# A change to a kernel

A Trainium2 kernel in raw Bass. Each change is traced through the code before it is run; then its result is given, and at the end why.

## The inputs

The reference program's inputs, by name, type and shape:

~~~text
L0_attn_x: float32 [2, 1024, 128]
L0_attn_Wq: float32 [16, 128, 64]
L0_attn_Wk: float32 [16, 128, 64]
L0_attn_Wv: float32 [16, 128, 64]
L0_attn_Wo: float32 [1024, 128]
L0_attn_gamma: float32 [128]
L0_attn_beta: float32 [128]
L0_ffn_shared_w1: float32 [512, 128]
L0_ffn_shared_b1: float32 [512]
L0_ffn_shared_w2: float32 [128, 512]
L0_ffn_shared_b2: float32 [128]
L0_ffn_router_w: float32 [8, 128]
L0_ffn_router_b: float32 [8]
L0_ffn_spec_w1: float32 [8, 512, 128]
L0_ffn_spec_b1: float32 [8, 512]
L0_ffn_spec_w2: float32 [8, 128, 512]
L0_ffn_spec_b2: float32 [8, 128]
~~~

## The kernel

This version passes the check below. Parts that the changes do not touch are left out, as marked.

~~~python
import concourse.bass as bass
from concourse import mybir
from contextlib import ExitStack, contextmanager
def macaron_block_kernel(nc, x, w1s, w1e, w2s, w2e, b1s, b1e, b2s, b2e, rw, rb, wq, wk, wv, wo, gamma, beta, out):
    f32, f16, bf16, i32 = mybir.dt.float32, mybir.dt.float16, mybir.dt.bfloat16, mybir.dt.int32
    ALU, ACT, AX = mybir.AluOpType, mybir.ActivationFunctionType, mybir.AxisListType
    P = 128
    D = x.shape[2]
    NT = x.shape[1]
    S = 1024
    NB = NT * P // S
    QT = S // P
    E = wq.shape[2]
    NH = wq.shape[1]
    NEX = w1e.shape[1] + 1
    NR = NEX - 1
    F = w1e.shape[2]
    FC = F // P
    TB = 4
    NBLK = NT // TB
    BLK = TB * P
    EPS, EPS_Y = 1e-5, 1e-3
    W1_UP = 64.0
    WA_UP = 16.0
    M_UP = 64.0
    B2_UP = 2 * W1_UP * W1_UP
    NEG = -1e30
    SCALE = float(E) ** -0.5
    NHEADS = NB * NH
    VW = E + 1
    PAIRS = NH * E // P
    KCH = [(j, P * j, 512 - P * j) for j in range(4)] + [(j, 512, 512) for j in range(4)] + \
          [(j, P * j, S - P * j) for j in range(4, QT)]
    NCH = len(KCH)
    POFF = [sum(c[2] for c in KCH[:k]) for k in range(NCH)]
    PW = sum(c[2] for c in KCH)
    KIDX = {(j, 0 if q0 < 512 else 1): k for k, (j, q0, n) in enumerate(KCH)}
    DIAG = [k for k, (j, q0, n) in enumerate(KCH) if q0 == P * j]
    by_width = {}
    for ch in [(i, 0, P * (i + 1)) for i in range(4)] + \
            [c for i in range(4, QT) for c in ((i, 0, 512), (i, 512, P * (i + 1) - 512))]:
        by_width.setdefault(ch[2], []).append(ch)
    QCH = [by_width[n].pop() for n in (512, 512, 384, 256, 512, 512, 128, 256, 512, 384, 512, 128)]
    assert len(QCH) == NCH and not any(by_width.values())
    BLOCKS = [(i, j) for i in range(QT) for j in range(i + 1)]
    BPS = len(BLOCKS) // NCH
    POOL_LO = [4, 6]
    MT_SLOT = 6
    PROJ_SLOTS = {0: 0, 3: 1}
    T_SLOTS = {1: 0, 3: 1}
    WO_SLOTS = {5: 0, 7: 1}
    V_SLOT = 10
    COMB_STEP = 0
    CT_STEP = 5
    POST_STAT, POST_NORM, POST_T = 1, 1, 4
    PEEL = 5, 3
    Y_STAT, Y_NORM = 3, 3
    PRE_STEPS = (5, 5), (5, 5)
    PRE_T, ROUTE = 7, 8
    SPLIT_AT = {0: (2,), 1: (3,), 2: (4,), 3: (5, 6), 4: (7, 8)}
    NEWTON = 3
    LAG = 2
    HRING = LAG + 1
    nc.disable_value_cache = True
    @contextmanager
    def kept_addresses():
        nc.disable_value_cache = False
        yield
        nc.disable_value_cache = True
    ctx = ExitStack()
    with ctx:
        def sb(name, shape, dt=f32):
            return ctx.enter_context(nc.sbuf_tensor(name, shape, dt))
        def sem(name):
            return ctx.enter_context(nc.semaphore(name))
        bank = [ctx.enter_context(nc.psum_tensor(f"bank{i}", [P, 512], f32)) for i in range(8)]
        res = sb("res", [P, NT, D])
        acc = sb("acc", [P, NT, D])
        res2, acc2 = (t[:, :, :].rearrange("p t d -> p (t d)") for t in (res, acc))
        xn = sb("xn", [P, TB, D])
        xa = sb("xa", [P, TB, D])
        xT = sb("xT", [P, BLK])
        xh = sb("xh", [P, NT * P], f16)
        xl = sb("xl", [P, NT * P], f16)
        stats = sb("stats", [P, TB, 6])
        mv = sb("mv", [P, TB, 2])
        veps = sb("veps", [P, TB])
        rstd = sb("rstd", [P, TB])
        corr = sb("corr", [P, TB])
        half = sb("half", [P, TB], i32)
        w1h = sb("w1h", [P, NEX * F], f16)
        w1l = sb("w1l", [P, NEX * F], f16)
        w2h = sb("w2h", [P, NEX, FC * D], f16)
        w2l = sb("w2l", [P, NEX, FC * D], f16)
        b1 = sb("b1", [P, NEX * FC])
        b2 = sb("b2", [NEX, D])
        rw_sb = sb("rw_sb", [P, NEX - 1])
        rb_sb = sb("rb_sb", [P, NEX - 1])
        wqk_h = sb("wqk_h", [P, NH * 2 * E], f16)
        wqk_l = sb("wqk_l", [P, NH * 2 * E], f16)
        wqk_h4, wqk_l4 = (w[:, :].rearrange("p (h i e) -> p h i e", i=2, h=NH) for w in (wqk_h, wqk_l))
        wv_h = sb("wv_h", [P, NH * E], f16)
        wv_l = sb("wv_l", [P, NH * E], f16)
        wo_sb = sb("wo_sb", [P, PAIRS, D])
        gam = sb("gam", [P, D])
        bet = sb("bet", [P, D])
        identf = sb("identf", [P, P])
        identh = sb("identh", [P, P], f16)
        identb = sb("identb", [P, P], bf16)
        tri = sb("tri", [P, P], bf16)
        rev = sb("rev", [P, NEX - 1])
        lg = sb("lg", [P, TB, NR])
        lg2 = sb("lg2", [P, TB, NR])
        rk = sb("rk", [P, TB, NR])
        sel = [sb(f"sel{i}", [P, TB, NR]) for i in range(2)]
        top = [sb(f"top{i}", [P, TB]) for i in range(2)]
        wgt = [sb(f"wgt{i}", [P, TB]) for i in range(2)]
        first = sb("first", [P, TB])
        diff = sb("diff", [P, TB])
        tanh = sb("tanh", [P, TB])
        comb = sb("comb", [P, TB, NEX])
        probs = [sb(f"probs{i}", [P, 2 * PW], f16) for i in range(2)]
        ph = [t[:, 0:PW] for t in probs]
        pl = [t[:, PW:2 * PW] for t in probs]
        NRING = 6
        p32 = [sb(f"p32_{i}", [P, 512]) for i in range(NRING)]
        hh = [sb(f"hh{i}", [P, S], f16) for i in range(2)]
        ll = [sb(f"ll{i}", [P, S], f16) for i in range(2)]
        qsks = sb("qsks", [P, 8 * S], f16)
        qs = [qsks[:, i * S:(i + 1) * S] for i in range(4)]
        ks = [qsks[:, (4 + i) * S:(5 + i) * S] for i in range(4)]
        qms = sb("qms", [E + 2, 4 * S], f16)
        qm = [qms[:, i * S:(i + 1) * S] for i in range(4)]
        km = [sb(f"km{i}", [E + 2, S], f16) for i in range(4)]
        vh = [sb(f"vh{i}", [P, QT, VW], f16) for i in range(4)]
        vl = [sb(f"vl{i}", [P, QT, E], f16) for i in range(4)]
        v32 = [sb(f"v32_{i}", [P, QT, E]) for i in range(2)]
        hpair = [sb(f"hpair{i}", [P, QT, 2 * E]) for i in range(NB)]
        hpT = [sb(f"hpT{i}", [P, BLK]) for i in range(2)]
        stage = probs[0][:, :].bitcast(f32)[:, 0:NEX * F]
        hid = [qsks[:, i * FC * BLK:(i + 1) * FC * BLK] for i in range(4)] + \
              [t[:, :, :].rearrange("p t e -> p (t e)").bitcast(f16) for t in hpair]
        hid = [t.rearrange("p (c n) -> p c n", c=FC) for t in hid]
        hidh, hidl = [hid[0], hid[1], hid[4]], [hid[2], hid[3], hid[5]]
        stage2 = [probs[1][:, :].bitcast(f32)[:, e * FC * D:(e + 1) * FC * D] for e in range(NEX)]
        combT = qms[:, :].bitcast(f32)[0:NEX, 0:BLK]
        h32 = [t[:, :] for t in p32] + [t[:, :, :].rearrange("p t e -> p (t e)") for t in v32] + \
              [t[:, :].bitcast(f32) for t in hh + ll]
        mpart = sb("mpart", [P, QT, 2])
        negm = sb("negm", [P, QT])
        mhl = sb("mhl", [P, 2 * QT], f16)
        mrows = sb("mrows", [2 * QT, P], f16)
        rsum = sb("rsum", [P, 2, TB])
        S_BANK, A_BANK, O_BANK, J_BANK, V_BANK = bank[0:2], bank[2:4], bank[4:6], bank[6], bank[7]
        H_BANK, Y_BANK, T_BANK = bank[0:4], bank[4:7], bank[7]
        x_in = [sem(f"x_in{g}") for g in range(NBLK)]
        w1_in = [sem(f"w1_in{e}") for e in range(NEX)]
        w2_in = [sem(f"w2_in{e}") for e in range(NEX)]
        rw_in, b1_in, b2_in, wa_in, wo_in, out_done = (sem(n) for n in
            ("rw_in", "b1_in", "b2_in", "wa_in", "wo_in", "out_done"))
        const_ready, const2_ready, w_hi = sem("const_ready"), sem("const2_ready"), sem("w_hi")
        w1_ready, w2_dve, w2_pool, b2_scaled, wa_ready = (sem(n) for n in
            ("w1_ready", "w2_dve", "w2_pool", "b2_scaled", "wa_ready"))
        pre_step, post_step, y_step, router_step, weight_step = (sem(n) for n in
            ("pre_step", "post_step", "y_step", "router_step", "weight_step"))
        pre_xn, pre_T, pre_xT, pre_xh, pre_xl = (sem(n) for n in ("pre_xn", "pre_T", "pre_xT", "pre_xh", "pre_xl"))
        post_xn, post_T, post_xh, xa_free = (sem(n) for n in ("post_xn", "post_T", "post_xh", "xa_free"))
        beta_added, y_scaled, y_added = sem("beta_added"), sem("y_scaled"), sem("y_added")
        lg_psum, tanh_ready, comb_ready, cT_psum = (sem(n) for n in ("lg_psum", "tanh_ready", "comb_ready", "cT_psum"))
        t_read = sem("t_read")
        h_psum, h32_ready, hidh_ready, hidl_ready, y_psum, acc_ready = (sem(n) for n in
            ("h_psum", "h32_ready", "hidh_ready", "hidl_ready", "y_psum", "acc_ready"))
        v_psum, v_ready = sem("v_psum"), sem("v_ready")
        proj_done, hi_ready, lo_ready, stack_in = sem("proj_done"), sem("hi_ready"), sem("lo_ready"), sem("stack_in")
        ph_ready, pl_ready, pool_lo_ready = sem("ph_ready"), sem("pl_ready"), sem("pool_lo_ready")
        v32_ready, vl_ready = sem("v32_ready"), sem("vl_ready")
        aux_done, max_done, mhl_ready, mT_psum, mrows_ready, mrow_in = (sem(n) for n in
            ("aux_done", "max_done", "mhl_ready", "mT_psum", "mrows_ready", "mrow_in"))
        main_done, exp_done, mask_done, pv_done, norm_done = (sem(n) for n in
            ("main_done", "exp_done", "mask_done", "pv_done", "norm_done"))
        hT_psum, hT_ready, wo_psum, y_ready = sem("hT_psum"), sem("hT_ready"), sem("wo_psum"), sem("y_ready")
        pool_step = sem("pool_step")
        def scnt(per, f, it, c, plus=0):
            n = per * (f * NEX * NBLK + c) + plus
            return n if it is None else it * (per * NEX) + n
        def bcnt(per, f, it, b, plus=0):
            n = per * (f * NBLK + b) + plus
            return n if it is None else it * per + n
        def t_uses(f, it, b, use):
            per = 3 if f else 4
            if use in ("pre", "route"):
                n = (3 + per * (b - 1) if it is not None or b > 0 else 0) + (use == "route")
            elif use == "comb":
                n = 2 + per * b
            else:
                n = 5 + per * b if it is not None or b + 1 < NBLK else 3 + per * b
            n += f * (4 * NBLK)
            return n if it is None else it * per + n
        def block_cols(it, b):
            return slice(b * BLK, (b + 1) * BLK) if it is None else bass.ds(it * BLK + b * BLK, BLK)
        def tile_cols(it, t):
            return slice(t * D, (t + 1) * D) if it is None else bass.ds(it * (TB * D) + t * D, D)
        def run_steps(eng, f, step):
            for s in range(PEEL[f]):
                step(None, s)
            with eng.Fori(0, NBLK - 1) as it:
                for c in range(PEEL[f], PEEL[f] + NEX):
                    step(it, c)
            for s in range(PEEL[f] + NEX * (NBLK - 1), NEX * NBLK):
                step(None, s)
        STAT_STEPS, ROUTER_STEPS, WEIGHT_STEPS = 5 + 3 * NEWTON, 12, 2
        def has_next(it, c):
            return it is not None or c // NEX + 1 < NBLK
        def head_of(it, c):
            return it * 2 + c // 2 if it is not None else c // 2
        def cnt(per, it, c, plus=0):
            return per * c + plus if it is None else it * (4 * per) + (per * c + plus)
        def wait_count(eng, s, v):
            if not isinstance(v, int) or v > 0:
                eng.wait_ge(s, v)
        def pair_cnt(per, it, c, plus=0):
            done = 2 * (c // 4) + (c % 2)
            return per * done + plus if it is None else it * (2 * per) + (per * done + plus)
        def wait_split(eng, it, c, k):
            while k < 0:
                c, k = c - 1, k + NCH
            if k in POOL_LO:
                wait_count(eng, pool_lo_ready, cnt(len(POOL_LO), it, c, POOL_LO.index(k) + 1))
            else:
                before = len([j for j in range(k) if j not in POOL_LO])
                wait_count(eng, pl_ready, cnt(NCH - len(POOL_LO), it, c, before + 1))
        def ends_pair(n, it, c):
            return live(n, it, c) and n % 4 >= 2
        def live(n, it, c):
            return it is not None or 0 <= n < NHEADS
        FIRST = 2
        LAST = FIRST + (NHEADS - 3 - FIRST) // 4 * 4 - 1
        def run_periods(eng, period, before_last=lambda: None):
            for t in range(-3, FIRST):
                period(None, t)
            with eng.Fori(0, (LAST + 1 - FIRST) // 4) as it:
                for c in range(FIRST, FIRST + 4):
                    period(it, c)
            for t in range(LAST + 1, NHEADS + 2):
                if t == NHEADS + 1:
                    before_last()
                period(None, t)
        block = ctx.enter_context(nc.Block())
        @block.sync
        def _(sp):
            def tokens(g):
                sp.dma_start(res[:, TB * g:TB * (g + 1), :], x[:, TB * g:TB * (g + 1), :]).then_inc(x_in[g], 16)
            def weights(e):
                w1, w2 = (w1s, w2s) if e == NR else (w1e[:, e], w2e[:, e])
                sp.dma_start(stage[:, e * F:(e + 1) * F], w1).then_inc(w1_in[e], 16)
                sp.dma_start(stage2[e], w2.rearrange("p c d -> p (c d)")).then_inc(w2_in[e], 16)
            tokens(0)
            sp.dma_start(rw_sb[:, :], rw).then_inc(rw_in, 16)
            sp.dma_start(rb_sb[:, :], rb.partition_broadcast(P)).then_inc(rw_in, 16)
            weights(0)
            sp.dma_start(b1[:, 0:NR * FC], b1e.rearrange("p e f -> p (e f)")).then_inc(b1_in, 16)
            sp.dma_start(b1[:, NR * FC:], b1s).then_inc(b1_in, 16)
            weights(1)
            weights(2)
            tokens(1)
            for e in range(3, NEX):
                weights(e)
            sp.dma_start(b2[0:NR, :], b2e).then_inc(b2_in, 16)
            sp.dma_start(b2[NR:NEX, :], b2s).then_inc(b2_in, 16)
            for g in range(2, NBLK):
                tokens(g)
            sp.dma_start(gam[:, :], gamma.partition_broadcast(P)).then_inc(wo_in, 16)
            sp.dma_start(bet[:, :], beta.partition_broadcast(P)).then_inc(wo_in, 16)
            sp.dma_start(wo_sb[:, :, :], wo).then_inc(wo_in, 16)
            sp.wait_ge(w1_ready, NEX)
            for i, w in enumerate((wq, wk, wv)):
                sp.dma_start(stage[:, i * NH * E:(i + 1) * NH * E], w.rearrange("p h e -> p (h e)")).then_inc(wa_in, 16)
            def period(it, c):
                if live(c + 3, it, c):
                    b, r = (c + 3) % 4, (c + 3) % 2
                    wait_count(sp, main_done, cnt(NCH, it, c, 0))
                    wait_count(sp, stack_in, cnt(16 * 6, it, c, 3 * 16 * 6))
                    sp.wait_ge(hi_ready, cnt(2, it, c, 8))
                    sp.dma_start(qs[b][0:E, :], hh[r][0:E, :]).then_inc(stack_in, 16)
                    sp.dma_start(qm[b][0:E, :], hh[r][0:E, :]).then_inc(stack_in, 16)
                    sp.dma_start(ks[b][0:E, :], hh[r][E:P, :]).then_inc(stack_in, 16)
                    sp.dma_start(ks[b][E:P, :], hh[r][E:P, :]).then_inc(stack_in, 16)
                    sp.wait_ge(lo_ready, cnt(2, it, c, 8))
                    sp.dma_start(qs[b][E:P, :], ll[r][0:E, :]).then_inc(stack_in, 16)
                    sp.dma_start(km[b][0:E, :], ll[r][E:P, :]).then_inc(stack_in, 16)
                if live(c + 1, it, c):
                    sp.wait_ge(mrows_ready, cnt(1, it, c, 2))
                    sp.dma_start(qm[(c + 1) % 4][E:E + 2, :].rearrange("r (i q) -> r i q", i=QT),
                                 mrows[:, :]).then_inc(mrow_in, 16)
            run_periods(sp, period)
            for g in range(NBLK):
                sp.wait_ge(acc_ready, scnt(TB, 1, None, NEX * (g + 1)))
                sp.dma_start(out[:, TB * g:TB * (g + 1), :], res[:, TB * g:TB * (g + 1), :]).then_inc(out_done, 16)
            sp.wait_ge(out_done, 16 * NBLK)
        @block.gpsimd
        def _(pool):
            steps = [0]
            def link(ins):
                steps[0] += 1
                ins.then_inc(pool_step, 1)
                pool.wait_ge(pool_step, steps[0])
            def identity(t):
                link(nc.gpsimd.memset(t[:, :], 0.0))
                return nc.gpsimd.affine_select(out=t[:, :], in_=t[:, :], compare_op=ALU.not_equal, fill=1.0, base=0,
                                               pattern=[[-1, P]], channel_multiplier=1)
            link(identity(identf))
            pool.nop().then_inc(xa_free, 1)
            for e in range(NR):
                link(nc.gpsimd.memset(rev[:, e:e + 1], float(NR - e)))
            nc.gpsimd.memset(comb[:, :, NR:NEX], 0.5 / W1_UP).then_inc(const_ready, 1)
            for e in range(1, NEX):
                pool.wait_ge(w_hi, 2 * e + 2)
                link(nc.gpsimd.tensor_scalar(stage2[e], stage2[e], W1_UP, None, ALU.mult))
                nc.gpsimd.tensor_tensor(w2l[:, e, :], stage2[e], w2h[:, e, :], ALU.subtract).then_inc(w2_pool, 1)
            pool.wait_ge(b2_in, 32)
            nc.gpsimd.tensor_scalar(b2[:, :], b2[:, :], B2_UP, None, ALU.mult).then_inc(b2_scaled, 1)
            link(identity(identh))
            link(identity(identb))
            link(nc.gpsimd.memset(tri[:, :], 0.0))
            link(nc.gpsimd.affine_select(out=tri[:, :], in_=tri[:, :], compare_op=ALU.is_ge, fill=NEG, base=0,
                                         pattern=[[-1, P]], channel_multiplier=1))
            for i in range(4):
                link(nc.gpsimd.memset(km[i][E:E + 2, :], M_UP))
            nc.gpsimd.memset(mpart[:, :, :], -3e38)
            for i in range(3):
                nc.gpsimd.memset(vh[i][:, :, E:VW], 1.0)
            nc.gpsimd.memset(vh[3][:, :, E:VW], 1.0).then_inc(const2_ready, 1)
            pool.wait_ge(wa_in, 48)
            NE = NH * E
            link(nc.gpsimd.tensor_scalar(stage[:, 0:3 * NE], stage[:, 0:3 * NE], WA_UP, None, ALU.mult))
            for i in range(2):
                src = stage[:, i * NE:(i + 1) * NE].rearrange("p (h e) -> p h e", e=E)
                link(nc.gpsimd.tensor_copy(wqk_h4[:, :, i, :], src))
                nc.gpsimd.tensor_tensor(wqk_l4[:, :, i, :], src, wqk_h4[:, :, i, :], ALU.subtract).then_inc(wa_ready, 1)
            link(nc.gpsimd.tensor_copy(wv_h[:, :], stage[:, 2 * NE:3 * NE]))
            nc.gpsimd.tensor_tensor(wv_l[:, :], stage[:, 2 * NE:3 * NE], wv_h[:, :], ALU.subtract).then_inc(wa_ready, 1)
            pool.wait_ge(wo_in, 48)
            for g in range(NBLK):
                pool.wait_ge(post_xn, TB * (g + 1))
                nc.gpsimd.tensor_copy(acc[:, TB * g:TB * (g + 1), :], xa[:, :, :]).then_inc(xa_free, 1)
                rv = res[:, TB * g:TB * (g + 1), :]
                nc.gpsimd.tensor_tensor(rv, rv, bet[:, :].unsqueeze(1).to_broadcast([P, TB, D]),
                                        ALU.add).then_inc(beta_added, 1)
            def period(it, c):
                if live(c, it, c):
                    for k in sorted(DIAG + POOL_LO):
                        if k in POOL_LO:
                            n = KCH[k][2]
                            pool.wait_ge(ph_ready, cnt(NCH, it, c, k + 1))
                            nc.gpsimd.tensor_tensor(pl[c % 2][:, POFF[k]:POFF[k] + n], p32[k % NRING][:, 0:n],
                                                    ph[c % 2][:, POFF[k]:POFF[k] + n],
                                                    ALU.subtract).then_inc(pool_lo_ready, 1)
                            continue
                        pool.wait_ge(exp_done, cnt(NCH, it, c, k + 1))
                        pool.nop(nofuse=True)
                        d = p32[k % NRING][:, 0:P]
                        nc.gpsimd.affine_select(out=d, in_=d, compare_op=ALU.is_ge, fill=0.0, base=0,
                                                pattern=[[1, P]], channel_multiplier=-1).then_inc(mask_done, 1)
                if live(c + 1, it, c):
                    pool.wait_ge(v32_ready, cnt(1, it, c, 2))
                    nc.gpsimd.tensor_tensor(vl[(c + 1) % 4][:, :, :], v32[(c + 1) % 2][:, :, :],
                                            vh[(c + 1) % 4][:, :, 0:E], ALU.subtract).then_inc(vl_ready, 1)
            run_periods(pool, period)
        @block.scalar
        def _(act):
            def evacuate_pre(f, it, b):
                act.wait_ge(pre_T, bcnt(1, f, it, b, 1))
                act.nop(nofuse=True)
                nc.scalar.copy(xT[:, :], T_BANK[:, :]).then_inc(pre_xT, 1)
                nc.scalar.copy(xh[:, block_cols(it, b)], T_BANK[:, :]).then_inc(pre_xh, 1)
            def evacuate_post(it, b):
                act.wait_ge(post_T, bcnt(1, 0, it, b, 1))
                act.nop(nofuse=True)
                nc.scalar.copy(xh[:, block_cols(it, b)], T_BANK[:, :]).then_inc(post_xh, 1)
            def split_hi(e, first=True, second=True):
                if first:
                    act.wait_ge(w1_in[e], 16)
                    nc.scalar.mul(w1h[:, e * F:(e + 1) * F], stage[:, e * F:(e + 1) * F], W1_UP).then_inc(w_hi, 1)
                if second:
                    act.wait_ge(w2_in[e], 16)
                    nc.scalar.mul(w2h[:, e, :], stage2[e], W1_UP).then_inc(w_hi, 1)
            def ffn(f):
                def step(it, c):
                    e, b = c % NEX, c // NEX
                    buf = e % HRING
                    def gelu(j):
                        slot = (FC * e + j) % len(h32)
                        act.wait_ge(h_psum, scnt(FC, f, it, c, j + 1))
                        wait_count(act, hidl_ready, scnt(FC, f, it, c, j + 1 - len(h32)))
                        act.nop(nofuse=True)
                        nc.scalar.activation(h32[slot], H_BANK[j][:, :], ACT.Gelu_apprx_tanh,
                                             bias=b1[:, e * FC + j:e * FC + j + 1],
                                             scale=1.0 / W1_UP).then_inc(h32_ready, 1)
                    def hi(j):
                        slot = (FC * e + j) % len(h32)
                        act.wait_ge(h32_ready, scnt(FC, f, it, c, j + 1))
                        wait_count(act, y_psum, scnt(TB, f, it, c, -TB * (HRING - 1)))
                        nc.scalar.copy(hidh[buf][:, j, :], h32[slot]).then_inc(hidh_ready, 1)
                    gelu(0)
                    for j in range(1, FC):
                        gelu(j)
                        hi(j - 1)
                    hi(FC - 1)
                    if f == 0 and it is None:
                        for expert in SPLIT_AT.get(c, ()):
                            split_hi(expert)
                    if e == COMB_STEP:
                        act.wait_ge(router_step, bcnt(ROUTER_STEPS, f, it, b, ROUTER_STEPS))
                        nc.scalar.activation(tanh[:, :], diff[:, :], ACT.Tanh, scale=0.5).then_inc(tanh_ready, 1)
                    if e == CT_STEP:
                        act.wait_ge(cT_psum, bcnt(1, f, it, b, 1))
                        nc.scalar.copy(combT, T_BANK[0:NEX, :]).then_inc(t_read, 1)
                    if e == POST_T and f == 0 and (it is not None or b > 0):
                        evacuate_post(it, b - 1)
                    if e == PRE_T and has_next(it, c):
                        evacuate_pre(f, it, b + 1)
                run_steps(act, f, step)
            split_hi(0, second=False)
            evacuate_pre(0, None, 0)
            split_hi(0, first=False)
            split_hi(1)
            act.wait_ge(b1_in, 32)
            ffn(0)
            evacuate_post(None, NBLK - 1)
            def period(it, c):
                for k in range(NCH):
                    if live(c, it, c):
                        j, q0, n = KCH[k]
                        act.wait_ge(main_done, cnt(NCH, it, c, k + 1))
                        wait_split(act, it, c, k - NRING)
                        nc.scalar.activation(p32[k % NRING][:, 0:n], S_BANK[k % 2][:, 0:n], ACT.Exp,
                                             scale=SCALE).then_inc(exp_done, 1)
                    k1, c1 = (k - 1) % NCH, c if k >= 1 else c - 1
                    if live(c1, it, c):
                        n = KCH[k1][2]
                        if k1 in DIAG:
                            act.wait_ge(mask_done, cnt(8, it, c1, DIAG.index(k1) + 1))
                        else:
                            act.wait_ge(exp_done, cnt(NCH, it, c1, k1 + 1))
                        if k1 == 0:
                            wait_count(act, pv_done, cnt(2, it, c, -2))
                        nc.scalar.copy(ph[c1 % 2][:, POFF[k1]:POFF[k1] + n], p32[k1 % NRING][:, 0:n]).then_inc(ph_ready, 1)
                    if k == MT_SLOT + 1 and live(c + 1, it, c):
                        act.wait_ge(mT_psum, cnt(1, it, c, 2))
                        wait_count(act, mrow_in, cnt(16, it, c, 16))
                        nc.scalar.copy(mrows[:, :], J_BANK[:, :].bitcast(f16)[0:2 * QT, 0:P]).then_inc(mrows_ready, 1)
                    if k - 1 in PROJ_SLOTS and live(c + 3, it, c):
                        g = PROJ_SLOTS[k - 1]
                        act.wait_ge(proj_done, cnt(2, it, c, 6 + g + 1))
                        if g == 0:
                            wait_count(act, stack_in, cnt(16 * 6, it, c, 2 * 16 * 6))
                        nc.scalar.mul(hh[(c + 3) % 2][:, 512 * g:512 * g + 512], J_BANK[:, :],
                                      1.0 / WA_UP).then_inc(hi_ready, 1)
                    if k in T_SLOTS and ends_pair(c - 2, it, c):
                        q = T_SLOTS[k]
                        act.wait_ge(hT_psum, pair_cnt(2, it, c - 2, q + 1))
                        nc.scalar.copy(hpT[q][:, :], V_BANK[:, :]).then_inc(hT_ready, 1)
                    if k == V_SLOT and live(c + 1, it, c):
                        act.wait_ge(v_psum, cnt(1, it, c, 2))
                        nc.scalar.mul(vh[(c + 1) % 4][:, :, 0:E], V_BANK[:, :].rearrange("p (t e) -> p t e", e=E),
                                      1.0 / WA_UP).then_inc(v_ready, 1)
                        wait_count(act, vl_ready, cnt(1, it, c, 0))
                        nc.scalar.mul(v32[(c + 1) % 2][:, :, :], V_BANK[:, :].rearrange("p (t e) -> p t e", e=E),
                                      1.0 / WA_UP).then_inc(v32_ready, 1)
            run_periods(act, period)
            evacuate_pre(1, None, 0)
            ffn(1)
        @block.vector
        def _(dve):
            def chain(s, per, f, it, b):
                done = [0]
                def link(ins):
                    done[0] += 1
                    ins.then_inc(s, 1)
                    dve.wait_ge(s, bcnt(per, f, it, b, done[0]))
                return link
            def statistics(link, src, it, b, eps):
                for j in range(TB):
                    last = nc.vector.bn_stats(stats[:, j, :], src[:, tile_cols(it, TB * b + j)])
                link(last)
                dve.nop(nofuse=True)
                for j in range(TB):
                    last = nc.vector.bn_aggr(mv[:, j, :], stats[:, j, :])
                link(last)
                link(nc.vector.tensor_scalar(veps[:, :], mv[:, :, 1], eps, None, ALU.add))
                link(nc.vector.tensor_scalar(half[:, :], veps[:, :].bitcast(i32), 1, None, ALU.logical_shift_right))
                link(nc.vector.tensor_scalar(rstd[:, :].bitcast(i32), half[:, :], -1.0, float(0x5f3759df),
                                             ALU.mult, ALU.add))
                for _ in range(NEWTON):
                    link(nc.vector.tensor_tensor(corr[:, :], rstd[:, :], rstd[:, :], ALU.mult))
                    link(nc.vector.scalar_tensor_tensor(corr[:, :], corr[:, :], -0.5, veps[:, :], ALU.mult, ALU.mult))
                    link(nc.vector.scalar_tensor_tensor(rstd[:, :], corr[:, :], 1.5, rstd[:, :], ALU.add, ALU.mult))
            def normalise(dst, src, it, b, done):
                for j in range(TB):
                    nc.vector.tensor_scalar(dst[:, j, :], src[:, tile_cols(it, TB * b + j)], mv[:, j, 0:1],
                                            rstd[:, j:j + 1], ALU.subtract, ALU.mult).then_inc(done, 1)
            def low_part(it, b, hi_there, count):
                dve.wait_ge(hi_there, count)
                cols = block_cols(it, b)
                return nc.vector.tensor_tensor(xl[:, cols], T_BANK[:, :], xh[:, cols], ALU.subtract).then_inc(t_read, 1)
            def over(t):
                return t[:, :].unsqueeze(2).to_broadcast([P, TB, NR])
            def pick(link, i, src):
                link(nc.vector.tensor_reduce(top[i][:, :], src, AX.X, ALU.max))
                link(nc.vector.tensor_tensor(rk[:, :, :], src, over(top[i]), ALU.is_equal))
                rv = rev[:, :].unsqueeze(1).to_broadcast([P, TB, NR])
                link(nc.vector.tensor_tensor(rk[:, :, :], rk[:, :, :], rv, ALU.mult))
                link(nc.vector.tensor_reduce(first[:, :], rk[:, :, :], AX.X, ALU.max))
                link(nc.vector.tensor_tensor(sel[i][:, :, :], rk[:, :, :], over(first), ALU.is_equal))
            def choose(f, it, b):
                link = chain(router_step, ROUTER_STEPS, f, it, b)
                dve.wait_ge(lg_psum, bcnt(1, f, it, b, 1))
                rbv = rb_sb[:, :].unsqueeze(1).to_broadcast([P, TB, NR])
                nc.vector.tensor_tensor(lg[:, :, :], T_BANK[:, 0:TB * NR].rearrange("p (t e) -> p t e", t=TB),
                                        rbv, ALU.add).then_inc(t_read, 1)
                dve.wait_ge(t_read, t_uses(f, it, b, "route") + 1)
                pick(link, 0, lg[:, :, :])
                link(nc.vector.scalar_tensor_tensor(lg2[:, :, :].rearrange("p t e -> p (t e)"),
                                                    sel[0][:, :, :].rearrange("p t e -> p (t e)"), NEG,
                                                    lg[:, :, :].rearrange("p t e -> p (t e)"), ALU.mult, ALU.add))
                pick(link, 1, lg2[:, :, :])
                link(nc.vector.tensor_tensor(diff[:, :], top[1][:, :], top[0][:, :], ALU.subtract))
            def weigh(f, it, b):
                link = chain(weight_step, WEIGHT_STEPS, f, it, b)
                dve.wait_ge(tanh_ready, bcnt(1, f, it, b, 1))
                nc.vector.tensor_scalar(wgt[0][:, :], tanh[:, :], -0.25 / W1_UP, 0.25 / W1_UP, ALU.mult, ALU.add)
                link(nc.vector.tensor_scalar(wgt[1][:, :], tanh[:, :], 0.25 / W1_UP, 0.25 / W1_UP, ALU.mult, ALU.add))
                nc.vector.tensor_tensor(sel[0][:, :, :], sel[0][:, :, :], over(wgt[0]), ALU.mult)
                link(nc.vector.tensor_tensor(sel[1][:, :, :], sel[1][:, :, :], over(wgt[1]), ALU.mult))
                nc.vector.tensor_tensor(comb[:, :, 0:NR], sel[0][:, :, :], sel[1][:, :, :], ALU.add).then_inc(comb_ready, 1)
                dve.wait_ge(comb_ready, bcnt(1, f, it, b, 1))
            def post_statistics(it, b):
                dve.wait_ge(acc_ready, bcnt(TB * NEX, 0, it, b, TB * NEX))
                statistics(chain(post_step, STAT_STEPS, 0, it, b), res2, it, b, EPS)
            def post_normalise(it, b):
                dve.wait_ge(xa_free, bcnt(1, 0, it, b, 1))
                normalise(xa, res2, it, b, post_xn)
            def ffn(f):
                def low(it, c):
                    e = c % NEX
                    for j in range(FC):
                        dve.wait_ge(hidh_ready, scnt(FC, f, it, c, j + 1))
                        nc.vector.tensor_tensor(hidl[e % HRING][:, j, :], h32[(FC * e + j) % len(h32)],
                                                hidh[e % HRING][:, j, :], ALU.subtract).then_inc(hidl_ready, 1)
                def combine(it, c):
                    e, b = c % NEX, c // NEX
                    dve.wait_ge(y_psum, scnt(TB, f, it, c, TB))
                    for j in range(TB):
                        if e > 0:
                            dve.wait_ge(acc_ready, scnt(TB, f, it, c, j + 1 - TB))
                        cols = tile_cols(it, TB * b + j)
                        nc.vector.scalar_tensor_tensor(res2[:, cols], Y_BANK[e % HRING][:, j * P:(j + 1) * P],
                                                       comb[:, j, e:e + 1], res2[:, cols],
                                                       ALU.mult, ALU.add).then_inc(acc_ready, 1)
# ... lines 560 to 592 left out
            def y_statistics(it, b):
                statistics(chain(y_step, STAT_STEPS, 0, it, b), acc2, it, b, EPS_Y)
            def y_normalise(it, b):
                for j in range(TB):
                    nc.vector.scalar_tensor_tensor(xa[:, j, :], acc2[:, tile_cols(it, TB * b + j)], mv[:, j, 0:1],
                                                   gam[:, :], ALU.subtract, ALU.mult).then_inc(y_scaled, 1)
                for j in range(TB):
                    cols = tile_cols(it, TB * b + j)
                    dve.wait_ge(y_scaled, bcnt(TB, 0, it, b, j + 1))
                    nc.vector.scalar_tensor_tensor(res2[:, cols], xa[:, j, :], rstd[:, j:j + 1], res2[:, cols],
                                                   ALU.mult, ALU.add).then_inc(y_added, 1)
            def pre_statistics(f, it, b):
                if f == 0 and it is None:
                    dve.wait_ge(x_in[b], 16)
                elif f == 0:
                    for g in range(1, NBLK):
                        dve.wait_ge(x_in[g], 16)
                else:
                    dve.wait_ge(y_added, bcnt(TB, 0, it, b, TB))
                statistics(chain(pre_step, STAT_STEPS, f, it, b), res2, it, b, EPS)
            def split_w1(e):
                dve.wait_ge(w_hi, 2 * e + 1)
                cols = slice(e * F, (e + 1) * F)
                nc.vector.scalar_tensor_tensor(w1l[:, cols], stage[:, cols], W1_UP, w1h[:, cols],
                                               ALU.mult, ALU.subtract).then_inc(w1_ready, 1)
# ... lines 618 to 635 left out
            def period(it, c):
                for k in range(NCH):
                    if live(c + 2, it, c):
                        i, k0, n = QCH[k]
                        dve.wait_ge(aux_done, cnt(NCH, it, c, 2 * NCH + k + 1))
                        if k == 0:
                            wait_count(dve, mhl_ready, cnt(3, it, c, 4))
                        nc.vector.tensor_reduce(mpart[:, i, k0 // 512:k0 // 512 + 1], A_BANK[k % 2][:, 0:n], AX.X,
                                                ALU.max).then_inc(max_done, 1)
                    if k - 1 in PROJ_SLOTS and live(c + 3, it, c):
                        g, r = PROJ_SLOTS[k - 1], (c + 3) % 2
                        cols = slice(512 * g, 512 * g + 512)
                        dve.wait_ge(hi_ready, cnt(2, it, c, 6 + g + 1))
                        if g == 0:
                            wait_count(dve, stack_in, cnt(16 * 6, it, c, 2 * 16 * 6))
                        nc.vector.scalar_tensor_tensor(ll[r][:, cols], J_BANK[:, :], 1.0 / WA_UP, hh[r][:, cols],
                                                       ALU.mult, ALU.subtract).then_inc(lo_ready, 1)
                    k2, c2 = (k - 2) % NCH, c if k >= 2 else c - 1
                    if live(c2, it, c) and k2 not in POOL_LO:
                        n = KCH[k2][2]
                        dve.wait_ge(ph_ready, cnt(NCH, it, c2, k2 + 1))
                        nc.vector.tensor_tensor(pl[c2 % 2][:, POFF[k2]:POFF[k2] + n], p32[k2 % NRING][:, 0:n],
                                                ph[c2 % 2][:, POFF[k2]:POFF[k2] + n], ALU.subtract).then_inc(pl_ready, 1)
                    if k in (4, 11) and live(c - 1, it, c):
                        q = k // 11
                        dve.wait_ge(pv_done, cnt(2, it, c, -2 + q + 1))
                        o = O_BANK[q][:, 0:TB * VW].rearrange("p (i e) -> p i e", e=VW)
                        nc.vector.reciprocal(rsum[:, q, :], o[:, :, E]).then_inc(norm_done, 1)
                        dve.wait_ge(norm_done, cnt(4, it, c, -4 + 2 * q + 1))
                        half = slice(E * ((c - 1) // 2 % 2), E * ((c - 1) // 2 % 2) + E)
                        nc.vector.tensor_tensor(hpair[(c - 1) % 2][:, TB * q:TB * (q + 1), half], o[:, :, 0:E],
                                                rsum[:, q, :].unsqueeze(2).to_broadcast([P, TB, E]),
                                                ALU.mult).then_inc(norm_done, 1)
                    if k in WO_SLOTS and ends_pair(c - 2, it, c):
                        q = WO_SLOTS[k]
                        dve.wait_ge(wo_psum, pair_cnt(2, it, c - 2, q + 1))
                        wait_count(dve, y_ready, pair_cnt(2, it, c - 2, q))
                        t0 = QT * (c % 2) + TB * q
                        yv = acc[:, t0:t0 + TB, :].rearrange("p t d -> p (t d)")
                        nc.vector.tensor_tensor(yv, V_BANK[:, :], yv, ALU.add).then_inc(y_ready, 1)
                if live(c + 2, it, c):
                    dve.wait_ge(max_done, cnt(NCH, it, c, 3 * NCH))
                    wait_count(dve, mT_psum, cnt(1, it, c, 2))
                    nc.vector.tensor_reduce(negm[:, :], mpart[:, :, :], AX.X, ALU.max, negate=True).then_inc(mhl_ready, 1)
                    dve.wait_ge(mhl_ready, cnt(3, it, c, 7))
                    nc.vector.tensor_scalar(mhl[:, 0:QT], negm[:, :], 1.0 / M_UP, None, ALU.mult).then_inc(mhl_ready, 1)
                    dve.wait_ge(mhl_ready, cnt(3, it, c, 8))
                    nc.vector.scalar_tensor_tensor(mhl[:, QT:2 * QT], negm[:, :], 1.0 / M_UP, mhl[:, 0:QT],
                                                   ALU.mult, ALU.subtract).then_inc(mhl_ready, 1)
# ... lines 685 to 692 left out
        def _(pe):
            def transpose_block(src, done):
                for j in range(TB):
                    last = nc.tensor.transpose(T_BANK[0:src.shape[2], j * P:(j + 1) * P], src[:, j, :], identf[:, :])
                last.then_inc(done, 1)
            def transpose_pre(f, it, b):
                pe.wait_ge(pre_xn, bcnt(TB, f, it, b, TB))
                wait_count(pe, t_read, t_uses(f, it, b, "pre"))
                transpose_block(xn, pre_T)
            def transpose_post(it, b):
                pe.wait_ge(post_xn, bcnt(TB, 0, it, b, TB))
                pe.wait_ge(t_read, t_uses(0, it, b, "post"))
                transpose_block(xa, post_T)
            def router(f, it, b):
                pe.wait_ge(pre_xT, bcnt(1, f, it, b, 1))
                pe.wait_ge(t_read, t_uses(f, it, b, "route"))
                for j in range(TB):
                    last = nc.tensor.matmul(T_BANK[:, j * NR:(j + 1) * NR], xT[:, j * P:(j + 1) * P],
                                            rw_sb[:, :], start=True, stop=True)
                last.then_inc(lg_psum, 1)
            def ffn(f):
                def up(it, c, j):
                    e, b = c % NEX, c // NEX
                    if j == 0 and f == 0:
                        pe.wait_ge(w1_ready, e + 1)
                    wait_count(pe, h32_ready, scnt(FC, f, it, c, j + 1 - FC))
                    tok, w = block_cols(it, b), slice(e * F + j * P, e * F + (j + 1) * P)
                    with kept_addresses():
                        nc.tensor.matmul(H_BANK[j][:, :], w1h[:, w], xh[:, tok], start=True, stop=False)
                        nc.tensor.matmul(H_BANK[j][:, :], w1h[:, w], xl[:, tok], start=False, stop=False)
                        nc.tensor.matmul(H_BANK[j][:, :], w1l[:, w], xh[:, tok], start=False,
                                         stop=True).then_inc(h_psum, 1)
                def down(it, c, j):
                    e, b = c % NEX, c // NEX
# ... lines 727 to 736 left out
                    if e == NEX - 1:
                        nc.tensor.matmul(y, combT[:, tok], b2[:, :], start=True, stop=False)
                    for k in range(FC):
                        wh, wl = w2h[:, e, k * D:(k + 1) * D], w2l[:, e, k * D:(k + 1) * D]
                        nc.tensor.matmul(y, hidh[buf][:, k, tok], wh, start=(k == 0 and e < NEX - 1), stop=False)
                        nc.tensor.matmul(y, hidh[buf][:, k, tok], wl, start=False, stop=False)
                        last = nc.tensor.matmul(y, hidl[buf][:, k, tok], wh, start=False, stop=(k == FC - 1))
                    last.then_inc(y_psum, 1)
                def step(it, c):
# ... lines 746 to 777 left out
            def period(it, c):
                m = c - 1
                waited = set()
                for k in range(NCH):
                    if live(c, it, c):
# ... lines 783 to 788 left out
                        dst, keys = S_BANK[k % 2][:, 0:n], slice(j * P, (j + 1) * P)
                        nc.tensor.matmul(dst, ks[b][:, keys], qs[b][:, q0:q0 + n], start=True, stop=False)
                        nc.tensor.matmul(dst, km[b][:, keys], qm[b][:, q0:q0 + n], start=False,
                                         stop=True).then_inc(main_done, 1)
                    if live(c + 2, it, c):
                        i, k0, n = QCH[k]
# ... lines 795 to 799 left out
                        last = nc.tensor.matmul(A_BANK[k % 2][:, 0:n], qs[b][:, i * P:(i + 1) * P], ks[b][:, k0:k0 + n],
                                                start=True, stop=not diag)
                        if diag:
                            last = nc.tensor.matmul(A_BANK[k % 2][:, n - P:n], identb[:, :], tri[:, :],
                                                    start=False, stop=True)
                        last.then_inc(aux_done, 1)
                    if k == MT_SLOT and live(c + 1, it, c):
# ... lines 807 to 811 left out
                    if k in PROJ_SLOTS and live(c + 3, it, c):
# ... lines 813 to 818 left out
                        with kept_addresses():
                            nc.tensor.matmul(J_BANK[:, :], wqk_h[:, wcol], xh[:, t0:t0 + 512], start=True, stop=False)
                            nc.tensor.matmul(J_BANK[:, :], wqk_h[:, wcol], xl[:, t0:t0 + 512], start=False, stop=False)
                            nc.tensor.matmul(J_BANK[:, :], wqk_l[:, wcol], xh[:, t0:t0 + 512], start=False,
                                             stop=True).then_inc(proj_done, 1)
                    if k in T_SLOTS and ends_pair(c - 2, it, c):
                        q = T_SLOTS[k]
# ... lines 826 to 835 left out
                    if k in WO_SLOTS and ends_pair(c - 2, it, c):
# ... lines 837 to 841 left out
                        with kept_addresses():
                            for j in range(TB):
                                last = nc.tensor.matmul(V_BANK[:, j * P:(j + 1) * P], hpT[q][:, j * P:(j + 1) * P],
                                                        wo_sb[:, bass.ds(pair, 1), :], start=True, stop=True)
                        last.then_inc(wo_psum, 1)
                    if k == V_SLOT and live(c + 1, it, c):
# ... lines 848 to 851 left out
                        with kept_addresses():
                            for j in range(QT):
                                tok = slice(((c + 1) % 2) * S + j * P, ((c + 1) % 2) * S + (j + 1) * P)
                                dst = V_BANK[:, j * E:(j + 1) * E]
                                nc.tensor.matmul(dst, xh[:, tok], wv_h[:, wv], start=True, stop=False)
                                nc.tensor.matmul(dst, xh[:, tok], wv_l[:, wv], start=False, stop=False)
                                last = nc.tensor.matmul(dst, xl[:, tok], wv_h[:, wv], start=False, stop=True)
                        last.then_inc(v_psum, 1)
                    if live(m, it, c):
                        for i, j in BLOCKS[BPS * k:BPS * (k + 1)]:
# ... lines 862 to 871 left out
                            o = O_BANK[q][:, (i % TB) * VW:(i % TB + 1) * VW]
                            nc.tensor.matmul(o, ph[m % 2][:, cols], vh[m % 4][:, j, :], start=(j == 0), stop=False)
                            nc.tensor.matmul(o[:, 0:E], ph[m % 2][:, cols], vl[m % 4][:, j, :], start=False, stop=False)
                            last = nc.tensor.matmul(o, pl[m % 2][:, cols], vh[m % 4][:, j, :], start=False, stop=(j == i))
                            if i == j and i % TB == TB - 1:
                                last.then_inc(pv_done, 1)
            run_periods(pe, period)
            ffn(1)
def kernel(L0_attn_x, L0_attn_Wq, L0_attn_Wk, L0_attn_Wv, L0_attn_Wo, L0_attn_gamma, L0_attn_beta,
# ... lines 881 to 885 left out
    P = 128
    B, S, D = L0_attn_x.shape
    NEX, F, _ = L0_ffn_spec_w1.shape
    NT, FC = B * S // P, F // P
# ... lines 890 to 907 left out
    }
    nc = bacc.Bacc("TRN2", target_bir_lowering=False, num_devices=1)
    arrays = {n: np.ascontiguousarray(a) for n, a in laid.items()}
    args = [nc.dram_tensor(n, a.shape, mybir.dt.from_np(a.dtype), kind="ExternalInput").ap() for n, a in arrays.items()]
    out = nc.dram_tensor("out", (P, NT, D), mybir.dt.float32, kind="ExternalOutput").ap()
# ... lines 913 to 917 left out
~~~

## The check

Each version is built for the chip and then run in the instruction-level simulator with its race detector on. The run must end, and the outputs must be finite and agree with the reference within bounds. A version can fail by a data race, a semaphore race, a deadlock, NaN or inf, wrong values, a read of memory that it has not written, or a refusal by the build. The simulator fills memory that was never written with NaN and refuses most reads of bytes that still belong to an earlier tile.

## Change 1, to the kernel above

~~~diff
--- before.py
+++ after.py
@@ -44,7 +44,7 @@
     assert len(QCH) == NCH and not any(by_width.values())
     BLOCKS = [(i, j) for i in range(QT) for j in range(i + 1)]
     BPS = len(BLOCKS) // NCH
-    POOL_LO = [4, 6]
+    POOL_LO = [1, 4, 6, 9]
     MT_SLOT = 6
     PROJ_SLOTS = {0: 0, 3: 1}
     T_SLOTS = {1: 0, 3: 1}
~~~

### Trace

1. The diff has one hunk: `POOL_LO = [4, 6]` becomes `[1, 4, 6, 9]`. It touches these uses:
   - `wait_split`, which holds the counts on `pool_lo_ready` and `pl_ready`.
   - The GpSimd `period` loop over `sorted(DIAG + POOL_LO)`, which covers `mask_done`, `pool_lo_ready`, `p32`, `ph` and `pl`.
   - The vector guard `k2 not in POOL_LO`, which covers `pl_ready`.
   - No buffer, shape or PSUM bank changes size.

2. The list values. `KCH` holds (j, q0, n):
   - k=0..3 are (0,0,512), (1,128,384), (2,256,256), (3,384,128).
   - k=4..7 are j=0..3 with q0=512, n=512.
   - k=8..11 are (4,512,512), (5,640,384), (6,768,256), (7,896,128).
   - `NCH` is 12. `DIAG` keeps q0 == 128·j, so it is [0,1,2,3,8,9,10,11], eight entries.
   - The old 4 and 6 lie outside `DIAG`. The new 1 and 9 lie inside it.

3. The counts in `wait_split`. Vector now makes 12 − 4 = 8 subtractions per head, and `NCH - len(POOL_LO)` is 8. For k=2, `before` counts only j=0, so the target is 2, which matches vector's order 0, 2. The `pl_ready` arithmetic therefore agrees. On the Pool side `len(POOL_LO)` is 4 increments per head, so the question is whether Pool makes exactly four.

4. The GpSimd list. `sorted(DIAG + POOL_LO)` is [0,1,1,2,3,4,6,8,9,9,10,11], with 1 and 9 each twice. The body opens with `if k in POOL_LO:` and ends that branch in `continue`. Both passes at k=1 thus take the subtraction branch, and so do both at k=9. One head would give six `pool_lo_ready` increments against the four expected, and six `mask_done` increments (k=0,2,3,8,10,11) against the eight in `cnt(8, it, c1, ...)`. The `affine_select` that masks chunks 1 and 9 is never issued. Which consequence is met first needs the first head traced.

5. Head 0, period c=0, in the unrolled part (`for t in range(-3, FIRST)`). In periods −3 to −1 `live(c, it, c)` is false, so the mask and subtraction code has not run.
   - Act, slot 0: waits `main_done` ≥ 1. `wait_split` for k=−6 becomes c=−1, k=6, with target 4·(−1)+3 = −1, which `wait_count` skips. The Exp then raises `exp_done` to 1.
   - Act, slot 1: Exp of chunk 1 raises `exp_done` to 2. For k1=0 it waits `mask_done` ≥ 1.
   - Pool, first entry k=0: waits `exp_done` ≥ 1, then `affine_select` raises `mask_done` to 1. Act copies `ph` chunk 0 and `ph_ready` becomes 1.

6. The next entries.
   - Pool, entry k=1: takes the subtraction branch and runs `pool.wait_ge(ph_ready, cnt(NCH, it, c, k + 1))`, which is `ph_ready` ≥ 2.
   - Act, slot 2: issues Exp of chunk 2, then k1=1 is in `DIAG`, so it runs `act.wait_ge(mask_done, cnt(8, it, c1, DIAG.index(k1) + 1))`, which is `mask_done` ≥ 2. Only after it would the copy raise `ph_ready` to 2.

7. Can anything else release either wait? In the printed code `mask_done` is incremented only by Pool's `affine_select`, and it stands at 1 while Pool is stopped at k=1. `ph_ready` is incremented only by act's copy, which sits behind its own wait. Pool waits for act and act waits for Pool. GpSimd and ScalarE queues are strict FIFO by the Trainium skill's PSUM page, and both waits sit in each engine's own program, so neither stream can step past its wait to Pool's k=2 mask, which would otherwise supply the second count. The cycle is closed.

8. The other engines. Vector at slot 2 gets `ph_ready` ≥ 1 and subtracts chunk 0; at slot 3 it skips k2=1, and at slot 4 it needs `ph_ready` ≥ 3 for k2=2, so it stops as well. PE later lacks the act steps. Parts of PE's `period` are left out, but no PE line could mask chunk 1 on Pool.

9. Could a different fault come earlier? Up to the stop, Pool has issued only the k=0 mask, in its usual order. The doubled subtractions, the surplus `pool_lo_ready` counts and the unmasked chunks lie behind the stopped wait and never run. At build, `POOL_LO.index` finds every value and the asserts concern `QCH` only. The subtraction's operands are all in SBUF, which GpSimd may reach.

10. Weighing. The cycle between Pool's `ph_ready` ≥ 2 and act's `mask_done` ≥ 2 is certain on every schedule in the first head. The count surplus and the missing causal mask would be faults too, but they are never reached. The forecast is a deadlock.

Verdict before the run: it deadlocks (chance of passing: 2 in 100).

### Result

The version deadlocked.

~~~text
DeadlockException: Deadlock detected!
simulate(): machine quiescent with 41 timeline(s) still parked — deadlock:
  core 0 I-11532: parked on SemWait { wait: SyncWait { sync_type: semaphore, id: 182, ant_name: Some("exp_done"), wait_mode: sem_ge_imm, wait_value: Some(4), wait_reg: None }, receive_overhead_ns: 29 }
  core 0 I-117: parked on SemWait { wait: SyncWait { sync_type: semaphore, id: 167, ant_name: Some("hi_ready"), wait_mode: sem_ge_imm, wait_value: Some(8), wait_reg: None }, receive_overhead_ns: 0 }
  core 0 I-2215: parked on SemWait { wait: SyncWait { sync_type: semaphore, id: 183, ant_name: Some("mask_done"), wait_mode: sem_ge_imm, wait_value: Some(2), wait_reg: None }, receive_overhead_ns: 8 }
[cut]
~~~

## Trying a fix

Steps 4 to 7 found this fault. `mask_done` ≥ 2 is ScalarE's wait for chunk 1; `exp_done` ≥ 4 likely belongs to PE's left-out lines, and `hi_ready` ≥ 8 to SP at c=0. The message is cut. Chunks 1 and 9 each need one mask, then one subtraction.

~~~diff
--- before.py
+++ after.py
@@ -349,5 +349,11 @@
             def period(it, c):
                 if live(c, it, c):
-                    for k in sorted(DIAG + POOL_LO):
+                    for k in sorted(set(DIAG + POOL_LO)):
+                        if k in DIAG:
+                            pool.wait_ge(exp_done, cnt(NCH, it, c, k + 1))
+                            pool.nop(nofuse=True)
+                            d = p32[k % NRING][:, 0:P]
+                            nc.gpsimd.affine_select(out=d, in_=d, compare_op=ALU.is_ge, fill=0.0, base=0,
+                                                    pattern=[[1, P]], channel_multiplier=-1).then_inc(mask_done, 1)
                         if k in POOL_LO:
                             n = KCH[k][2]
@@ -356,10 +362,4 @@
                                                     ph[c % 2][:, POFF[k]:POFF[k] + n],
                                                     ALU.subtract).then_inc(pool_lo_ready, 1)
-                            continue
-                        pool.wait_ge(exp_done, cnt(NCH, it, c, k + 1))
-                        pool.nop(nofuse=True)
-                        d = p32[k % NRING][:, 0:P]
-                        nc.gpsimd.affine_select(out=d, in_=d, compare_op=ALU.is_ge, fill=0.0, base=0,
-                                                pattern=[[1, P]], channel_multiplier=-1).then_inc(mask_done, 1)
                 if live(c + 1, it, c):
                     pool.wait_ge(v32_ready, cnt(1, it, c, 2))
~~~

Pool now makes eight masks and four subtractions per head, as `cnt(8, ...)` and `len(POOL_LO)` expect. The mask of chunk 1 frees ScalarE's copy, which frees Pool's subtraction. Pool then holds the chunk 2 mask until that copy, but the copy needs nothing later from Pool, so no new cycle appears. The left-out PE lines likely use `wait_split`; a fixed count there is the remaining risk. Chance of passing: 91 in 100.

The patched version passed the check.

The run confirms that the cycle is gone and that the waits in the left-out PE lines are met, though it does not show whether those lines use `wait_split`, as the forecast guessed; the patched version was not run on a chip. The patch cures the fault and keeps all four entries; mask 2 now waits behind subtraction 1, and mask 10 behind subtraction 9. "`hi_ready` ≥ 8 to SP at c=0" is not settled: vector's slot 4 waits for the same count.

## Why change 1 failed

The rule comes from the code: a wait needs an increment that does not stand behind that wait itself. Before the change `DIAG` and `POOL_LO` shared no index, so the branch ending in `continue` could not skip a mask. The Trainium skill's page on debugging hangs lists unsatisfiable semaphore waits as a hang cause, so a chip would hang too (not run).

The trace in hindsight. The forecast was right. Steps 6 and 7 decided it. The message prints ScalarE's `mask_done` ≥ 2; Pool's `ph_ready` ≥ 2 is not among the printed lines and follows from the code, and the patch that puts mask 1 ahead of that wait passes.

Step 8 is false in "at slot 4 it needs `ph_ready` ≥ 3 for k2=2, so it stops as well": earlier in vector's slot 4 body, `k - 1 in PROJ_SLOTS` holds for 3, and the wait there is `hi_ready` ≥ 6+1+1 = 8. ScalarE, stopped in slot 2, has given 7, so vector cannot pass that wait.

Step 9 is false in "Pool has issued only the k=0 mask": period −1 also issued head 0's `vl` subtraction, besides the setup work. Only the head's mask list stands at one entry.

The six-against-four and six-against-eight counts of step 4 recount correctly; the patched version gives the four and eight that the counts expect.

To carry over. When a list that selects a branch gains members of another list merged into the same loop, write out the merged list and check that each shared index still issues both its operations, with the producing one ahead of the wait that needs it.
